# A change to a kernel

A Trainium2 kernel in raw Bass. Each change is traced through the code before it is run; then its result is given, and at the end why.

## The inputs

From the reference program:

~~~python
kernel_name = 'mk_macaron_d1_jaxref_r8_033e99'
~~~

The reference program's inputs, by name, type and shape:

~~~text
L0_attn_x: float32 [4, 1024, 128]
L0_attn_norm1_w: float32 [128]
L0_attn_in_proj_w: float32 [548, 128]
L0_attn_conv_w: float32 [288, 4]
L0_attn_conv_b: float32 [288]
L0_attn_A_log: float32 [4, 16]
L0_attn_dt_bias: float32 [4]
L0_attn_D: float32 [4]
L0_attn_out_proj_w: float32 [128, 256]
L0_attn_norm2_w: float32 [128]
L0_attn_gate_w: float32 [352, 128]
L0_attn_up_w: float32 [352, 128]
L0_attn_down_w: float32 [128, 352]
L0_ffn_sw1: float32 [128, 256]
L0_ffn_sw2: float32 [128, 256]
L0_ffn_sw3: float32 [256, 128]
L0_ffn_ew1: float32 [8, 128, 256]
L0_ffn_ew2: float32 [8, 128, 256]
L0_ffn_ew3: float32 [8, 256, 128]
L0_ffn_rw: float32 [128, 8]
L0_ffn_rb: float32 [8]
~~~

## The kernel

This version passes the check below. Parts that the changes do not touch are left out, as marked.

~~~python
import numpy as np
import concourse.bass as bass
from concourse import mybir
from contextlib import ExitStack
F32 = mybir.dt.float32
F32R = mybir.dt.float32r
U32 = mybir.dt.uint32
I16 = mybir.dt.int16
BF16 = mybir.dt.bfloat16
ALU = mybir.AluOpType
ACT = mybir.ActivationFunctionType
P = 128
TOK = 4096
BT = 512
NB = TOK // BT
TT = BT // P
HID = 256
NE = 8
NT = 2 * TOK // P + NE
NPAIR = NT // 2
STRIDE = TOK + P
DUMMY = NE * STRIDE
ROW = P + 2
# ... lines 24 to 29 stand in the diff
SQ = SEQ // BT
DI = 256
NH = 4
DH = DI // NH
DS = 16
TAPS = 4
CH = 32
CT = P // CH
CB = BT // CH
FF = 352
# ... lines 40 to 50 left out
        self.eng, self.sem, self.per, self.turn, self.k = eng, sem, per, turn, 0
# ... lines 52 to 66 left out
def macaron(nc, A, out):
    ctx = ExitStack()
    with ctx:
# ... lines 70 to 76 left out
        ys = nc.dram_tensor("ys", [2 * TOK, P], F32, kind="Internal").ap()
        x = sb("x", [P, TOK // P, P])
        ident = sb("ident", [P, P])
# ... lines 80 to 102 left out
        rw = sb("rw", [P, NE])
        rb = sb("rb", [P, TT, NE])
        iota = sb("expert_iota", [P, TT * NE])
        minus_half = sb("minus_half", [P, 4, TT])
        earlier = sb("earlier", [P, P], BF16)
        ones = sb("ones", [P, P], BF16)
# ... lines 109 to 116 left out
        rows = sb("rows", [P, TOK // P, ROW])
        y_in = (rows.rearrange("p t c -> p (t c)")[:, 0:4 * TT * 2 * P].rearrange("p (r t c) -> p r t c", r=4, t=TT),
                arena[:, 0:NB * TT * 2 * P].rearrange("p (r t c) -> p r t c", r=NB, t=TT))
        xt = sb("xt", [P, 2, BT])
# ... lines 121 to 124 left out
        logits = sb("logits", [P, TT, NE])
# ... lines 126 to 128 left out
        gap = sb("gap", [P, TOK // P])
        gap_tanh = sb("gap_tanh", [P, TOK // P])
        share = sb("share", [P, 2, TOK // P])
        hot = sb("hot", [P, 2, 2, TT * NE])
        chosen = sb("chosen", [P, 2, TT * NE], BF16)
        base = sb("base", [P, NB + 1, NE])
# ... lines 135 to 145 left out
        ps_a = ps("ps_a", [P, 2, BT])
        ps_b = ps("ps_b", [P, 2, BT])
# ... lines 148 to 153 stand in the diff
        root_a = sb("root_a", [P, 1])
# ... lines 155 to 218 left out
        block_in = [sem(f"block_in{i}") for i in range(NB)]
        shared_in = sem("shared_in")
        experts_in = [sem(f"experts_in{i}") for i in range(2)]
        experts_down_in = sem("experts_down_in")
        small_in = sem("small_in")
        fill_stored = sem("fill_stored")
        pads_stored = sem("pads_stored")
        scattered = sem("scattered")
# ... lines 227 to 230 left out
        route_const = sem("route_const")
        rank_const = sem("rank_const")
        tokens_again = sem("tokens_again")
        shared_down_ready = sem("shared_down_ready")
# ... lines 235 to 239 left out
        xt_ps_ready = sem("xt_ps_ready")
        xt_ready = sem("xt_ready")
        logits_ps_ready = sem("logits_ps_ready")
# ... lines 243 to 247 left out
        rank_read = sem("rank_read")
        pos_ready = sem("pos_ready")
        a_ps_ready = sem("a_ps_ready")
        b_ps_ready = sem("b_ps_ready")
# ... lines 252 to 254 left out
        shared_added = sem("shared_added")
# ... lines 256 to 264 left out
        hid_e_done = sem("hid_e_done")
# ... lines 266 to 269 left out
        combined = sem("combined")
# ... lines 271 to 308 left out
        ROUTE_CONST = 9
# ... lines 310 to 326 left out
        def _(sp):
            xv = A["L0_attn_x"].rearrange("b (t p) d -> p (b t) d", p=P)
            for n in range(NB):
                sp.dma_start(x[:, n * TT:(n + 1) * TT, :], xv[:, n * TT:(n + 1) * TT, :]).then_inc(block_in[n], 16)
                if n == 0:
                    sp.dma_start(rw[:, :], A["L0_ffn_rw"]).then_inc(small_in, 16)
                    sp.dma_start(rb[:, :, :], A["L0_ffn_rb"].rearrange("(a b e) -> a b e", a=1, b=1)
                                 .broadcast_to([P, TT, NE])).then_inc(small_in, 16)
                if n == 1:
                    sp.dma_start(w_shared[:, 0:HID], A["L0_ffn_sw1"]).then_inc(shared_in, 16)
                    sp.dma_start(w_shared[:, HID:2 * HID], A["L0_ffn_sw2"]).then_inc(shared_in, 16)
                    sp.dma_start(w_shared_down[:, :, :], A["L0_ffn_sw3"].rearrange("(k p) d -> p k d", p=P)).then_inc(shared_in, 16)
# ... lines 339 to 355 left out
            sp.wait_ge(route_const, ROUTE_CONST)
# ... lines 357 to 360 left out
            for call in range(2):
# ... lines 362 to 368 left out
                sp.wait_ge(scattered, 16 * 2 * TOK // P * (call + 1))
                for i in range(NT):
                    if i and i % 18 == 0:
                        at += list(table(mybir.EngineType.SP, row_at, i, 18, DUMMY))
                    if i >= XIN:
                        sp.wait_ge(t_ps_ready, call * NPAIR + (i - XIN) // 2 + 1)
                        sp.wait_ge(dest_ready, call * NPAIR + (i - XIN) // 2 + 1)
                    sp.dma_start(x_tiles[:, i % XIN, :], xs[bass.ds(at[i], P), :]).then_inc(tile_in[i % XIN], 16)
                for r in range(YRING):
                    sp.wait_ge(y_stored[r], 32 * (NPAIR // YRING) * (call + 1))
                ring = BACK[call]
                for n in range(NB):
                    if n >= ring:
                        sp.wait_ge(combined, call * NB + n - ring + 1)
                    sp.dma_start(y_in[call][:, n % ring, :, :], yv[:, n * TT:(n + 1) * TT, :]).then_inc(block_in[n], 16)
            for n in range(NB):
                sp.wait_ge(combined, NB + n + 1)
                sp.dma_start(ov[:, n * TT:(n + 1) * TT, :], x[:, n * TT:(n + 1) * TT, :]).then_inc(out_stored, 16)
            sp.wait_ge(out_stored, 16 * NB)
        def pool_mixer_const(pool):
            m = mixer_const
            pool.memset(restart[:, :, :], 1.0).then_inc(m, 1)
            pool.memset(restart_small[:, :, :], 1.0).then_inc(m, 1)
            pool.memset(causal[:, :, :, :], 1.0).then_inc(m, 1)
            pool.memset(own_head[:, :], 1.0).then_inc(m, 1)
            pool.memset(halo_zero[:, :], 0.0).then_inc(m, 1)
            pool.memset(gram[:, :, :, :, :], 0.0).then_inc(m, 1)
            pool.memset(half8[:, :], 0.5).then_inc(m, 1)
            pool.memset(phase[:, 0, 0:1], 0.0).then_inc(m, 1)
            pool.memset(pow_in[:, 0:1], float(np.e)).then_inc(m, 1)
            pool.wait_ge(col_in, 16)
            pool.tensor_scalar(pow_in[:, 1:2], col[:, C_ALOG:C_ALOG + 1], 0.5, None, ALU.mult).then_inc(m, 1)
            pool.tensor_scalar(pow_in[:, 2:3], col[:, C_ALOG:C_ALOG + 1], -0.5, None, ALU.mult).then_inc(m, 1)
            pool.wait_ge(m, 11)
            pool.memset(restart[:, :, 0:1], 0.0).then_inc(m, 1)
            pool.memset(restart_small[:, :, 0:1], 0.0).then_inc(m, 1)
            pool.affine_select(out=causal[:, :, :, :], in_=causal[:, :, :, :], compare_op=ALU.is_ge, fill=0.0, base=0,
                               pattern=[[CH, CT], [0, NH], [1, CH]], channel_multiplier=-1).then_inc(m, 1)
            pool.affine_select(out=own_head[:, :], in_=own_head[:, :], compare_op=ALU.is_ge, fill=0.0, base=0,
                               pattern=[[-CH, NH], [0, DH]], channel_multiplier=1).then_inc(m, 1)
            pool.tensor_tensor(root_a[:, :], pow_in[:, 0:1], pow_in[:, 1:2], ALU.pow).then_inc(m, 1)
            pool.tensor_tensor(root_a_inv[:, :], pow_in[:, 0:1], pow_in[:, 2:3], ALU.pow).then_inc(m, 1)
            pool.wait_ge(m, 17)
            pool.affine_select(out=own_head[:, :], in_=own_head[:, :], compare_op=ALU.is_ge, fill=0.0, base=CH - 1,
                               pattern=[[CH, NH], [0, DH]], channel_multiplier=-1).then_inc(m, 1)
        def pool_clear_features(pool):
            pool.memset(bf, 0.0).then_inc(features_clear, 1)
            pool.memset(cfx, 0.0).then_inc(features_clear, 1)
        def pool_norms(pool, b, q):
# ... lines 418 to 430 left out
            step(pool.tensor_scalar(asmall[:, 3, :], asmall[:, 2, :], RMS_EPS, None, ALU.add))
# ... lines 432 to 438 stand in the diff
                pool.tensor_tensor(bc_n[:, 1, :], bc_n[:, 0, :], half8[:, :], ALU.pow).then_inc(bc_norm_ready, 1)
            def c_places(b, q):
# ... lines 441 to 444 left out
                for h in range(NH):
                    rows = slice(h * CH, (h + 1) * CH)
                    pool.tensor_scalar(cfx[rows].rearrange("p t (j h c) -> p t j h c", j=CT, h=NH)[:, :, :, h, :],
                                       t4[rows].rearrange("p (t j c) -> p t j c", t=TT, j=CT),
# ... lines 449 to 484 left out
            def body(now, next, then):
                if then:
# ... lines 487 to 497 stand in the diff
                      allow_small_or_imprecise_dtypes=True).then_inc(route_const, 1)
            pool.iota(rows[:, :, P + 1], pattern=[[2 * P, TOK // P]], base=0, channel_multiplier=2,
                      allow_small_or_imprecise_dtypes=True).then_inc(route_const, 1)
            pool.iota(region[:, :], pattern=[[STRIDE, NE]], base=0, channel_multiplier=0,
                      allow_small_or_imprecise_dtypes=True).then_inc(route_const, 1)
            pool.iota(base[:, 0, :], pattern=[[STRIDE, NE]], base=0, channel_multiplier=0,
                      allow_small_or_imprecise_dtypes=True).then_inc(route_const, 1)
            pool.iota(tile_iota[:, :], pattern=[[1, NT]], base=0, channel_multiplier=0,
                      allow_small_or_imprecise_dtypes=True).then_inc(route_const, 1)
            pool.iota(tile_row[:, :], pattern=[[P, NT]], base=0, channel_multiplier=0,
                      allow_small_or_imprecise_dtypes=True).then_inc(route_const, 1)
            pool.memset(fill[:, 0:P], 0.0).then_inc(route_const, 1)
            pool.memset(fill[:, P:P + 1], -1.0).then_inc(route_const, 1)
            pool.memset(fill[:, P + 1:P + 2], float(4 * TOK)).then_inc(route_const, 1)
            pool.memset(ones[:, :], 1.0).then_inc(rank_const, 1)
            pool.memset(earlier[:, :], 1.0).then_inc(rank_const, 1)
            pool.wait_ge(rank_const, 2)
            pool.affine_select(out=earlier[:, :], in_=earlier[:, :], compare_op=ALU.is_gt, fill=0.0, base=0,
                               pattern=[[1, P]], channel_multiplier=-1).then_inc(rank_const, 1)
        def pool_rstd(pool, own, turn, blocks=1):
            at = slice(turn % NB, turn % NB + blocks)
            pool.wait_ge(mv_ready, turn + blocks)
            own.step(pool.tensor_scalar(var_eps[:, at, :], mv[:, at, :, 1], LN_EPS, None, ALU.add))
            own.settle()
            pool.tensor_tensor(rstd[:, at, :], var_eps[:, at, :], minus_half[:, 0:blocks, :], ALU.pow).then_inc(rstd_ready, blocks)
        def pool_scatter(pool, turn):
            n = turn % NB
            pool.wait_ge(pos_ready, turn + 1)
            for k in range(2):
                for t in range(TT):
                    pool.indirect_dma_start(xs, bass.IndirectOffsetOnAxis(pos[:, n, k * TT + t:k * TT + t + 1], 0),
                                            rows[:, n * TT + t, :], None).then_inc(scattered, 16)
        def pool_answers(pool, call, p):
            pair = call * NPAIR + p
            pool.wait_ge(dest_ready, pair + 1)
            pool.wait_ge(answer_ready, pair + 1)
            for j in range(2):
                i = 2 * p + j
# ... lines 536 to 557 stand in the diff
        def _(pool):
            own = Own(pool, own_pool)
            pool.memset(ident[:, :], 0.0).then_inc(ident_ready, 1)
            pool.memset(minus_half[:, :, :], -0.5).then_inc(ident_ready, 1)
# ... lines 562 to 570 stand in the diff
                           columns_in[:, IN_COLS - NH:].rearrange("p (h a) -> p h a", a=1).broadcast_to([P, NH, 2 * DS]),
                           ACT.Copy).then_inc(mixer_const_act, 1)
        def act_mixer(act):
# ... lines 574 to 577 left out
            def zt_copy(b, q):
# ... lines 579 to 583 left out
                own.step(act.activation(zt[:, 0:TAPS - 1], halo, ACT.Copy))
                own.settle()
                own.step(act.activation(zt[:, TAPS - 1:], pf_uz[1], ACT.Copy, scale=col[:, C_NORM1:C_NORM1 + 1]))
# ... lines 587 to 615 left out
            def theta(b, q):
# ... lines 617 to 619 left out
                act.activation(t2, t1, ACT.Copy, scale=root_a[:, :])
# ... lines 621 to 650 left out
            def tm_copy(b, q, k):
                act.wait_ge(tm_ps_ready, TT * (SQ * b + q) + k + 1)
                act.activation(tm[:, k % 2, :], pb_t[:, 0:DI + P], ACT.Copy).then_inc(tm_ready, 1)
            def mix_copy(b, q):
                n = SQ * b + q
                act.wait_ge(mix_f_ps_ready, n + 1)
                act.activation(mo, pb_ds, ACT.Copy).then_inc(mix_f_ready, 1)
            def hnt_copy(b, q):
                n = SQ * b + q
                act.wait_ge(hnt_ps_ready, n + 1)
                act.activation(hnt, pb_t, ACT.Copy, scale=col[:, C_NORM2:C_NORM2 + 1]).then_inc(hnt_ready, 1)
            def silu_gate(b, q, c):
                n = SQ * b + q
                rows = slice(0, min(P, FF - c * P))
                act.wait_ge(gate_ps_ready, FC * n + c + 1)
                act.activation(hf[rows, c, :], pb_gate[c][rows], ACT.Silu).then_inc(silu_g_done, 1)
            def ffn_copy(b, q):
                n = SQ * b + q
                act.wait_ge(ffn_ps_ready, n + 1)
                act.activation(mo, pb_down, ACT.Copy).then_inc(ffn_f_ready, 1)
            def body(now, next, then):
                if now and next:
# ... lines 673 to 678 stand in the diff
                    tm_copy(*now, 2)
# ... lines 680 to 726 left out
        def act_w_hi(act, e):
            act.wait_ge(experts_in[e // 4], 32)
# ... lines 729 to 737 stand in the diff
            if step >= 2:
                act.wait_ge(hid_done, step - 1)
            act.activation(silu_a[:, k, :], ps_a[:, k, :], ACT.Silu).then_inc(silu_done, 1)
# ... lines 741 to 743 left out
        def act_split(act, call, p):
            pair = call * NPAIR + p
# ... lines 746 to 748 left out
            act.activation(xt_hi[:, p % 2, :], ps_tr[:, p % 2, 0:2 * P], ACT.Copy).then_inc(hi_ready, 1)
        def act_silu_e(act, call, p):
            pair = call * NPAIR + p
            act.wait_ge(up_e_ps_ready, pair + 1)
            if pair >= 2:
                act.wait_ge(hid_e_done, pair - 1)
            act.activation(silu_a[:, p % 2, :].rearrange("p (j h) -> p j h", j=2), ps_pair[p % 2][:, :, 0:HID],
                           ACT.Silu).then_inc(silu_e_done, 1)
        def act_hid_t(act, call, p):
            pair = call * NPAIR + p
            act.wait_ge(ht_ps_ready, pair + 1)
# ... lines 760 to 777 stand in the diff
            for p in range(-1, NPAIR):
                if p + 1 < NPAIR:
                    act_silu_e(act, call, p + 1)
                if p >= 0:
                    act_hid_t(act, call, p)
                if p + 3 < NPAIR:
                    act_split(act, call, p + 3)
        @block.scalar
# ... lines 786 to 795 stand in the diff
                r = dve.tensor_tensor(w_tap[:, k, :], taps_in.rearrange("p (k c) -> p k c", k=TAPS)[:, k, :],
                                      columns_in[:, DI:2 * DI + 2 * DS], ALU.mult)
            r.then_inc(mixer_const_dve, 1)
# ... lines 799 to 811 left out
        def dve_mixer_norm(dve, b, q):
# ... lines 813 to 816 left out
            for t in range(TT):
# ... lines 818 to 824 stand in the diff
                owns[0].settle()
# ... lines 826 to 957 left out
            def state_update(b, q, k):
# ... lines 959 to 964 left out
                last = CT * CT + CT
# ... lines 966 to 970 left out
                dve.scalar_tensor_tensor(state[:, (k + 1) % 2, :], state[:, k % 2, :], decay[:, q, k, last:last + 1],
# ... lines 972 to 1010 left out
            def ffn_hidden(b, q, c):
                n = SQ * b + q
                rows = slice(0, min(P, FF - c * P))
# ... lines 1014 to 1017 left out
                dve.tensor_tensor(hf[rows, c, :], hf[rows, c, :], pb_up[c][rows], ALU.mult).then_inc(hf_ready, 1)
            def ffn_add(b, q):
                dve.wait_ge(ffn_t_ps_ready, SQ * b + q + 1)
# ... lines 1021 to 1026 stand in the diff
                    dve_mixer_stats(dve, *then)
                if now:
# ... lines 1029 to 1031 left out
                    bc_squares(*next)
                if now:
# ... lines 1034 to 1039 stand in the diff
                    gated_output(*now, 0)
                if next:
# ... lines 1042 to 1047 stand in the diff
                    state_update(*now, 2)
                if next:
# ... lines 1050 to 1082 left out
                if now:
                    ffn_add(*now)
# ... lines 1085 to 1100 stand in the diff
            dve.wait_ge(w_hi_ready, e + 1)
            dve.tensor_tensor(up_lo[:, e, :], w_raw[:, e, :], up_hi[:, e, :].bitcast(F32), ALU.subtract).then_inc(w_lo_ready, 1)
        def block_tiles(n):
            return slice(n * TT, (n + 1) * TT)
        def dve_stats(dve, own, turn):
            for t in range(TT):
                r = dve.bn_stats(stats[:, turn % NB, t, :], x[:, turn % NB * TT + t, :])
            own.step(r)
            own.settle()
            for t in range(TT):
                r = dve.bn_aggr(mv[:, turn % NB, t, :], stats[:, turn % NB, t, :])
            r.then_inc(mv_ready, 1)
        def dve_norm(dve, turn):
            dve.wait_ge(mv_ready, turn + 1)
            dve.wait_ge(rstd_ready, turn + 1)
            if turn == NB:
                dve.wait_ge(tokens_again, 1)
            for t in range(TT):
                at = turn % NB * TT + t
                r = dve.tensor_scalar(rows[:, at, 0:P], x[:, at, :], mv[:, turn % NB, t, 0:1], rstd[:, turn % NB, t:t + 1],
                                      ALU.subtract, ALU.mult)
            r.then_inc(rows_ready, 1)
# ... lines 1123 to 1129 stand in the diff
                r = dve.max(top[:, t, :], logits[:, t, :])
            own.step(r)
            own.settle()
            for t in range(TT):
                r = dve.max_index(top_i[:, t, :], top[:, t, :], logits[:, t, :])
            own.step(r)
            dve.tensor_tensor(gap[:, block_tiles(n)], top[:, :, 0], top[:, :, 1], ALU.subtract).then_inc(gap_ready, 1)
            own.settle()
            own.step(dve.tensor_copy(top_f[:, :, :], top_i[:, :, 0:2]))
            own.step(dve.tensor_copy(rows[:, block_tiles(n), P], top_i[:, :, 0]))
            own.settle()
            shape = [P, 2, TT, NE]
            own.step(dve.tensor_tensor(hot[:, turn % 2, :, :].rearrange("p k (t e) -> p k t e", t=TT),
                                       iota[:, :].rearrange("p (a t e) -> p a t e", a=1, t=TT).broadcast_to(shape),
                                       top_f[:, :, :].rearrange("p t (k a) -> p k t a", a=1).broadcast_to(shape),
                                       ALU.is_equal))
            own.settle()
            dve.tensor_tensor(chosen[:, turn % 2, :], hot[:, turn % 2, 0, :], hot[:, turn % 2, 1, :],
                              ALU.add).then_inc(chosen_ready, 1)
        def dve_places(dve, own, turn):
# ... lines 1150 to 1158 stand in the diff
            own.settle()
            own.step(dve.reduce_sum(pos_f[:, :], placed[:, :, :], axis=mybir.AxisListType.X))
            own.settle()
            dve.tensor_copy(pos[:, n, :], pos_f[:, :]).then_inc(pos_ready, 1)
        def dve_tiles(dve, own, call):
            dve.wait_ge(rank_read, NB * (call + 1))
            dve.tensor_copy(pad_row[:, :], base[:, NB, :]).then_inc(pads_ready, 1)
            count, steps, ends, skip = (small[:, i, :] for i in range(4))
            own.step(dve.tensor_tensor(count, base[:, NB, :], region[:, :], ALU.subtract))
# ... lines 1168 to 1189 left out
        def dve_hid(dve, turn, k):
            step = 2 * turn + k
            dve.wait_ge(silu_done, step + 1)
            dve.wait_ge(b_ps_ready, step + 1)
            if turn >= 2:
                dve.wait_ge(down_ps_ready, turn - 1)
            dve.tensor_tensor(hid[:, turn % 2, k, :], silu_a[:, k, :], ps_b[:, k, :], ALU.mult).then_inc(hid_done, 1)
        def dve_shared(dve, turn):
            n = turn % NB
            dve.wait_ge(down_ps_ready, turn + 1)
            dve.tensor_tensor(x[:, block_tiles(n), :], x[:, block_tiles(n), :],
                              ps_d.rearrange("p (t d) -> p t d", t=TT), ALU.add).then_inc(shared_added, 1)
# ... lines 1202 to 1205 left out
        def dve_split(dve, call, p):
            pair = call * NPAIR + p
# ... lines 1208 to 1216 left out
        def dve_hid_e(dve, call, p):
            pair = call * NPAIR + p
# ... lines 1219 to 1221 left out
            dve.tensor_tensor(hid[:, p % 2, 0, :].rearrange("p (j h) -> p j h", j=2),
                              silu_a[:, p % 2, :].rearrange("p (j h) -> p j h", j=2), ps_pair[p % 2][:, :, HID:],
                              ALU.mult).then_inc(hid_e_done, 1)
        def dve_answer(dve, call, p):
            pair = call * NPAIR + p
            dve.wait_ge(y_ps_ready, pair + 1)
            if p >= YRING:
                dve.wait_ge(y_stored[p % YRING], 32 * (call * (NPAIR // YRING) + p // YRING))
            dve.tensor_copy(y_out[:, p % YRING, :, :], ps_k[:, 0:2 * P].rearrange("p (j d) -> p j d", j=2)).then_inc(answer_ready, 1)
        def dve_combine(dve, own, call, n):
            dve.wait_ge(block_in[n], 16 * (call + 2))
            for k in range(2):
                for t in range(TT):
                    at = n * TT + t
                    r = dve.scalar_tensor_tensor(x[:, at, :], y_in[call][:, n % BACK[call], t, k * P:(k + 1) * P], share[:, k, at:at + 1],
                                                 x[:, at, :], ALU.mult, ALU.add)
                if k == 0:
# ... lines 1239 to 1278 stand in the diff
            for p in range(-1, NPAIR + 1):
                if p + 1 < NPAIR:
                    dve_hid_e(dve, call, p + 1)
                if p >= 1:
                    dve_answer(dve, call, p - 1)
# ... lines 1284 to 1298 stand in the diff
            pe.wait_ge(mixer_const_act, 1)
            pe.wait_ge(wm_in, 96)
        def pe_mixer(pe):
            def transposes(target, source, n=TT):
                for t in range(n):
                    r = pe.transpose(target[:, t * P:(t + 1) * P], source(t), ident[:, :])
# ... lines 1305 to 1310 left out
            def project(target, weights, taps, done):
# ... lines 1312 to 1314 left out
                r.then_inc(done, 1)
# ... lines 1316 to 1321 left out
            def project_z(b, q, k):
                if not first_block(b, q):
                    pe.wait_ge(silu_u_done, 2 * (SQ * b + q) + k + 1)
                else:
                    pe.wait_ge(answer_ready, NPAIR)
# ... lines 1327 to 1337 left out
            def bc_tokens(b, q):
                pe.wait_ge(silu_bc_done, SQ * b + q + 1)
                apart(pe)
                for t in range(TT):
                    r = pe.transpose(pf_uz[0][:, t * 2 * DS:(t + 1) * 2 * DS], bc_act[:, t * P:(t + 1) * P],
                                     ident[0:2 * DS, 0:2 * DS])
# ... lines 1344 to 1350 left out
            def token_major(b, q, k):
# ... lines 1352 to 1359 left out
                pe.transpose(pb_t[:, DI:DI + P], bf[:, k, (CT - 1) * P:CT * P], ident[:, :]).then_inc(tm_ps_ready, 1)
# ... lines 1361 to 1428 left out
                transposes(pb_o, lambda t: mo[:, t * P:(t + 1) * P]).then_inc(ffn_t_ps_ready, 1)
# ... lines 1430 to 1448 stand in the diff
                if now:
# ... lines 1450 to 1486 left out
        def pe_xt(pe, turn):
# ... lines 1488 to 1510 stand in the diff
            step = 2 * turn + k
# ... lines 1512 to 1517 stand in the diff
                      stop=True).then_inc(b_ps_ready, 1)
        def pe_down(pe, turn):
            pe.wait_ge(hid_done, 2 * turn + 2)
            after(pe, shared_added, turn)
            for t in range(TT):
                for k in range(2):
                    r = pe.matmul(ps_d[:, t * P:(t + 1) * P], hid[:, turn % 2, k, t * P:(t + 1) * P], w_shared_down[:, k, :],
                                  start=(k == 0), stop=(k == 1))
            r.then_inc(down_ps_ready, 1)
        def pe_tiles_t(pe, call, p):
            pair = call * NPAIR + p
            after(pe, lo_ready, pair - 1)
            for j in range(2):
                i = 2 * p + j
                pe.wait_ge(tile_in[i % XIN], 16 * ((call * NT + i) // XIN + 1))
                r = pe.transpose(ps_tr[:, p % 2, j * P:(j + 1) * P], x_tiles[:, i % XIN, 0:P], ident[:, :])
            r.then_inc(t_ps_ready, 1)
        def pe_up_e(pe, call, p, which):
            pair = call * NPAIR + p
            pe.wait_ge(lo_ready, pair + 1)
            after(pe, hid_e_done, pair - 1)
# ... lines 1539 to 1547 left out
        def pe_hid_t(pe, call, p):
            pair = call * NPAIR + p
            pe.wait_ge(hid_e_done, pair + 1)
            after(pe, ht_ready, pair)
            for j in range(2):
                for k in range(2):
                    at = (2 * j + k) * P
                    r = pe.transpose(ps_d[:, at:at + P], hid[:, p % 2, 0, at:at + P], ident[:, :])
            r.then_inc(ht_ps_ready, 1)
        def pe_down_e(pe, call, p, which):
            pair = call * NPAIR + p
            pe.wait_ge(ht_ready, pair + 1)
            after(pe, answer_ready, pair)
            for j in range(2):
                for k in range(2):
                    at = (2 * j + k) * P
                    r = pe.matmul(ps_k[:, j * P:(j + 1) * P], hid_t[:, p % 2, at:at + P],
# ... lines 1565 to 1595 stand in the diff
            pe_tiles_t(pe, call, 0)
            pe_tiles_t(pe, call, 1)
            for p in range(-1, NPAIR + 1):
                if p + 1 < NPAIR:
# ... lines 1600 to 1602 left out
                if 0 <= p < NPAIR:
# ... lines 1604 to 1606 left out
                if p + 3 < NPAIR:
                    pe_tiles_t(pe, call, p + 3)
# ... lines 1609 to 1618 stand in the diff
    from concourse.bass_utils import run_bass_kernel_spmd as run
# ... lines 1620 to 1651 left out
~~~

## The check

Each version is built for the chip and then run in the instruction-level simulator with its race detector on. The run must end, and the outputs must be finite and agree with the reference within bounds. A version can fail by a data race, a semaphore race, a deadlock, NaN or inf, wrong values, a read of memory that it has not written, or a refusal by the build. The simulator fills memory that was never written with NaN and refuses most reads of bytes that still belong to an earlier tile.

## Change 1, to the kernel above

~~~diff
--- before.py
+++ after.py
@@ -24,6 +24,7 @@
 XIN = 8
 YRING = 4
 BACK = (4, NB)
+LATE = 4
 LN_EPS = 1e-5
 NSEQ = 4
 SEQ = TOK // NSEQ
@@ -148,6 +149,14 @@
         ps_go = ps("ps_go", [P, 2, BT])
         ps_tr = ps("ps_tr", [P, 2, BT])
         ps_pair = (ps_a, ps_b)
+        def xt_bank(turn):
+            return ps_b[:, 0, :] if turn >= NB else ps_t
+        def logits_bank(turn):
+            return ps_a[:, 0, :] if NB <= turn < 2 * NB - 1 else ps_r
+        def rank_bank(turn):
+            if turn < NB:
+                return ps_k
+            return ps_a[:, 0, 2 * TT * NE:] if turn < 2 * NB - 1 else ps_r[:, 2 * TT * NE:]
         ps_d, ps_k = ps_go[:, 0, :], ps_go[:, 1, :]
         ps_t, ps_r = ps_tr[:, 0, :], ps_tr[:, 1, :]
         col = sb("col", [P, NCOL])
@@ -432,7 +441,7 @@
             step(pool.tensor_tensor(asmall[:, 0, :], asmall[:, 3, :], minus_half[:, 0, :], ALU.pow))
             pool.tensor_tensor(azr[:, :], arstd[:, q, :], asmall[:, 0, :], ALU.mult).then_inc(arstd_ready, 1)
             own.close()
-        def pool_mixer(pool):
+        def pool_mixer(pool, own_ffn):
             def bc_norms(b, q):
                 n = SQ * b + q
                 pool.wait_ge(bc_n2_ready, n + 1)
@@ -487,11 +496,18 @@
                     pool_norms(pool, *then)
                 if next:
                     bc_norms(*next)
+                if now and SQ * now[0] + now[1] >= 1:
+                    pool_scatter(pool, NB + SQ * now[0] + now[1] - 1)
+                if next:
                     log_refs(*next)
                 if now:
                     tail(*now)
                 if next:
                     c_places(*next)
+                if not now:
+                    pool_tokens_again(pool)
+                if now:
+                    pool_rstd(pool, own_ffn, NB + SQ * now[0] + now[1])
             in_order(pool, lambda n: pool_norms(pool, *n), body)
         def pool_route_const(pool):
             pool.iota(iota[:, :], pattern=[[0, TT], [1, NE]], base=0, channel_multiplier=0,
@@ -536,22 +552,20 @@
                 pool.indirect_dma_start(ys, bass.IndirectOffsetOnAxis(dest[:, i:i + 1], 0),
                                         y_out[:, p % YRING, j, :], None, bounds_check=2 * TOK - 1,
                                         oob_is_err=False).then_inc(y_stored[p % YRING], 16)
-        def pool_ffn(pool, own, call):
-            if call:
-                pool.wait_ge(combined, NB)
-                pool.iota(rows[:, :, P + 1], pattern=[[2 * P, TOK // P]], base=0, channel_multiplier=2,
-                          allow_small_or_imprecise_dtypes=True).then_inc(tokens_again, 1)
+        def pool_route(pool, own):
             for n in range(4):
-                pool_rstd(pool, own, call * NB + n)
-                if call == 0 and n == 0:
+                pool_rstd(pool, own, n)
+                if n == 0:
                     pool_route_const(pool)
             for n in range(NB):
-                pool_scatter(pool, call * NB + n)
+                pool_scatter(pool, n)
                 if n == 0:
-                    pool_rstd(pool, own, call * NB + 4, 4)
-            if call == 0:
-                pool_clear_features(pool)
-                pool_mixer_const(pool)
+                    pool_rstd(pool, own, 4, 4)
+        def pool_tokens_again(pool):
+            pool.wait_ge(combined, NB)
+            pool.iota(rows[:, :, P + 1], pattern=[[2 * P, TOK // P]], base=0, channel_multiplier=2,
+                      allow_small_or_imprecise_dtypes=True).then_inc(tokens_again, 1)
+        def pool_experts(pool, call):
             for p in range(NPAIR):
                 pool_answers(pool, call, p)
         @block.gpsimd
@@ -562,9 +576,13 @@
             pool.wait_ge(ident_ready, 2)
             pool.affine_select(out=ident[:, :], in_=ident[:, :], compare_op=ALU.not_equal, fill=1.0, base=0,
                                pattern=[[-1, P]], channel_multiplier=1).then_inc(ident_ready, 1)
-            pool_ffn(pool, own, 0)
-            pool_mixer(pool)
-            pool_ffn(pool, own, 1)
+            pool_route(pool, own)
+            pool_clear_features(pool)
+            pool_mixer_const(pool)
+            pool_experts(pool, 0)
+            pool_mixer(pool, own)
+            pool_scatter(pool, 2 * NB - 1)
+            pool_experts(pool, 1)
         def act_mixer_const(act):
             act.wait_ge(conv_in, 32)
             act.activation(w_dt.rearrange("p (h c) -> p h c", h=NH),
@@ -673,6 +691,8 @@
                     dt_parts(*next)
                 if now:
                     tm_copy(*now, 1)
+                if now and SQ * now[0] + now[1] >= 1:
+                    act_xt(act, NB + SQ * now[0] + now[1] - 1)
                 if now and next:
                     softplus(*next)
                 if now:
@@ -729,9 +749,17 @@
             act.activation(up_hi[:, e, :], w_raw[:, e, :], ACT.Copy).then_inc(w_hi_ready, 1)
         def act_xt(act, turn):
             act.wait_ge(xt_ps_ready, turn + 1)
-            if turn >= 2:
+            if 2 <= turn < NB:
                 act.wait_ge(b_ps_ready, 2 * (turn - 1))
-            act.activation(xt[:, turn % 2, :], ps_t, ACT.Copy).then_inc(xt_ready, 1)
+            if turn >= NB:
+                act.wait_ge(logits_ps_ready, turn - 1)
+            act.activation(xt[:, turn % 2, :], xt_bank(turn), ACT.Copy).then_inc(xt_ready, 1)
+        def act_xt_again(act, n):
+            act.wait_ge(xt_ps_ready, 2 * NB + n + 1)
+            act.wait_ge(logits_ps_ready, 2 * NB)
+            if n >= 2:
+                act.wait_ge(b_ps_ready, 2 * (NB + n - 1))
+            act.activation(xt[:, n % 2, :], ps_t, ACT.Copy).then_inc(xt_ready, 1)
         def act_silu(act, turn, k):
             step = 2 * turn + k
             act.wait_ge(a_ps_ready, step + 1)
@@ -760,18 +788,23 @@
             if pair >= 2:
                 act.wait_ge(y_ps_ready, pair - 1)
             act.activation(hid_t[:, p % 2, :], ps_d, ACT.Copy).then_inc(ht_ready, 1)
-        def act_ffn(act, call):
-            act_xt(act, call * NB)
+        def act_route(act):
+            act_xt(act, 0)
             for n in range(NB):
-                turn = call * NB + n
-                act_silu(act, turn, 0)
+                act_silu(act, n, 0)
                 if n + 1 < NB:
-                    act_xt(act, turn + 1)
-                act_silu(act, turn, 1)
-                if call == 0:
-                    act_w_hi(act, n)
-            if call == 0:
-                act_mixer_const(act)
+                    act_xt(act, n + 1)
+                act_silu(act, n, 1)
+                act_w_hi(act, n)
+            act_mixer_const(act)
+        def act_shared(act, start, end):
+            act_xt_again(act, start)
+            for n in range(start, end):
+                act_silu(act, NB + n, 0)
+                if n + 1 < end:
+                    act_xt_again(act, n + 1)
+                act_silu(act, NB + n, 1)
+        def act_experts(act, call):
             act_tanh(act, call)
             act_split(act, call, 0)
             act_split(act, call, 1)
@@ -786,10 +819,15 @@
         def _(act):
             act.wait_ge(shared_in, 48)
             act.activation(w_shared_down[:, :, :], w_shared_down[:, :, :], ACT.Copy, scale=0.5).then_inc(shared_down_ready, 1)
-            act_ffn(act, 0)
+            act_route(act)
+            act_experts(act, 0)
             act.wait_ge(mixer_const, MIXER_CONST)
             act_mixer(act)
-            act_ffn(act, 1)
+            act_xt(act, 2 * NB - 1)
+            act_shared(act, 0, LATE)
+            act_experts(act, 1)
+            act.wait_ge(hid_e_done, 2 * NPAIR)
+            act_shared(act, LATE, NB)
         def dve_mixer_const(dve):
             dve.wait_ge(conv_in, 32)
             for k in range(TAPS):
@@ -818,7 +856,7 @@
                 r = dve.tensor_scalar(zn[:, t, :], x_tile(b, q, t), amv[:, q, t, 0:1], azr[:, t:t + 1],
                                       ALU.subtract, ALU.mult)
             r.then_inc(zn_ready, 1)
-        def dve_mixer(dve, combine):
+        def dve_mixer(dve, own):
             owns = [None]
             def step(instruction):
                 owns[0].step(instruction)
@@ -1021,6 +1059,10 @@
                 dve.tensor_tensor(x_block(b, q), x_block(b, q), pb_o.rearrange("p (t d) -> p t d", t=TT),
                                   ALU.add).then_inc(mixer_done, 1)
             def body(now, next, then):
+                routed = now and SQ * now[0] + now[1] >= 1
+                turn = NB + SQ * now[0] + now[1] - 1 if now else 0
+                if routed:
+                    dve_norm(dve, turn)
                 if now:
                     gram_copy(*now, 1)
                 if then:
@@ -1034,6 +1076,8 @@
                     gram_copy(*now, 2)
                     state_update(*now, 1)
                     outputs(*now, 0)
+                if routed:
+                    dve_route(dve, own, turn)
                 if then:
                     dve_mixer_norm(dve, *then)
                 if now:
@@ -1042,6 +1086,8 @@
                     bc_normed(*next)
                 if now:
                     gram_copy(*now, 3)
+                if routed:
+                    dve_places(dve, own, turn)
                 if next:
                     theta_max(*next)
                 if now:
@@ -1085,16 +1131,20 @@
                 if next:
                     c_relative(*next)
                     h_start(*next)
+                if now:
+                    n = SQ * now[0] + now[1]
+                    dve.wait_ge(mixer_done, n + 1)
+                    dve_stats(dve, own, NB + n)
             def enter(n):
                 dve.wait_ge(mixer_const, MIXER_CONST)
-                combine(0)
+                dve_combine(dve, own, 0, 0)
                 dve.wait_ge(combined, 1)
                 dve_mixer_stats(dve, *n)
-                combine(1)
-                combine(2)
+                dve_combine(dve, own, 0, 1)
+                dve_combine(dve, own, 0, 2)
                 dve_mixer_norm(dve, *n)
                 for m in range(3, NB):
-                    combine(m)
+                    dve_combine(dve, own, 0, m)
                 dve.wait_ge(combined, NB)
             in_order(dve, enter, body)
         def dve_w_lo(dve, e):
@@ -1123,7 +1173,7 @@
         def dve_route(dve, own, turn):
             n = turn % NB
             dve.wait_ge(logits_ps_ready, turn + 1)
-            dve.tensor_tensor(logits[:, :, :], ps_r[:, 0:TT * NE].rearrange("p (t e) -> p t e", t=TT), rb[:, :, :],
+            dve.tensor_tensor(logits[:, :, :], logits_bank(turn)[:, 0:TT * NE].rearrange("p (t e) -> p t e", t=TT), rb[:, :, :],
                               ALU.add).then_inc(logits_read, 1)
             dve.wait_ge(logits_read, turn + 1)
             for t in range(TT):
@@ -1150,9 +1200,9 @@
             n = turn % NB
             dve.wait_ge(rank_ps_ready, turn + 1)
             own.step(dve.tensor_tensor(place[:, :].rearrange("p (t e) -> p t e", t=TT),
-                                       ps_k[:, 0:TT * NE].rearrange("p (t e) -> p t e", t=TT),
+                                       rank_bank(turn)[:, 0:TT * NE].rearrange("p (t e) -> p t e", t=TT),
                                        base[:, n:n + 1, :].broadcast_to([P, TT, NE]), ALU.add))
-            dve.tensor_tensor(base[:, n + 1, :], base[:, n, :], ps_k[:, TT * NE:TT * NE + NE], ALU.add).then_inc(rank_read, 1)
+            dve.tensor_tensor(base[:, n + 1, :], base[:, n, :], rank_bank(turn)[:, TT * NE:TT * NE + NE], ALU.add).then_inc(rank_read, 1)
             own.settle()
             own.step(dve.tensor_tensor(placed[:, :, :].rearrange("p (k t) e -> p k (t e)", k=2), hot[:, turn % 2, :, :],
                                        place[:, :].rearrange("p (a c) -> p a c", a=1).broadcast_to([P, 2, TT * NE]), ALU.mult))
@@ -1239,40 +1289,46 @@
                     own.step(r)
                     own.settle()
             r.then_inc(combined, 1)
-        def dve_ffn(dve, own, call):
-            first = call * NB
+        def dve_route_all(dve, own):
             for n in range(4):
-                if call == 0:
-                    dve.wait_ge(block_in[n], 16)
-                dve_stats(dve, own, first + n)
+                dve.wait_ge(block_in[n], 16)
+                dve_stats(dve, own, n)
                 if n < 2:
-                    dve_norm(dve, first + n)
-            if call == 0:
-                dve.wait_ge(small_in, 32)
-                dve.wait_ge(route_const, ROUTE_CONST)
-            dve_route(dve, own, first)
+                    dve_norm(dve, n)
+            dve.wait_ge(small_in, 32)
+            dve.wait_ge(route_const, ROUTE_CONST)
+            dve_route(dve, own, 0)
             for n in range(NB):
-                turn = first + n
-                dve_hid(dve, turn, 0)
+                dve_hid(dve, n, 0)
                 if n:
-                    dve_shared(dve, turn - 1)
+                    dve_shared(dve, n - 1)
                 if n + 2 < NB:
-                    dve_norm(dve, turn + 2)
-                dve_hid(dve, turn, 1)
+                    dve_norm(dve, n + 2)
+                dve_hid(dve, n, 1)
                 if n + 1 < NB:
-                    dve_route(dve, own, turn + 1)
-                dve_places(dve, own, turn)
+                    dve_route(dve, own, n + 1)
+                dve_places(dve, own, n)
                 if n == 0:
                     for m in range(4, NB):
-                        if call == 0:
-                            dve.wait_ge(block_in[m], 16)
-                        dve_stats(dve, own, first + m)
-                if call == 0:
-                    dve_w_lo(dve, n)
-            dve_tiles(dve, own, call)
-            dve_shared(dve, first + NB - 1)
-            if call == 0:
-                dve_mixer_const(dve)
+                        dve.wait_ge(block_in[m], 16)
+                        dve_stats(dve, own, m)
+                dve_w_lo(dve, n)
+            dve_tiles(dve, own, 0)
+            dve_shared(dve, NB - 1)
+            dve_mixer_const(dve)
+        def dve_route_last(dve, own):
+            last = 2 * NB - 1
+            dve_norm(dve, last)
+            dve_route(dve, own, last)
+            dve_places(dve, own, last)
+            dve_tiles(dve, own, 1)
+            for n in range(LATE):
+                dve_hid(dve, NB + n, 0)
+                if n:
+                    dve_shared(dve, NB + n - 1)
+                dve_hid(dve, NB + n, 1)
+            dve_shared(dve, NB + LATE - 1)
+        def dve_experts(dve, own, call):
             dve_gates(dve, own, call)
             dve_split(dve, call, 0)
             dve_split(dve, call, 1)
@@ -1284,15 +1340,29 @@
                 if p + 3 < NPAIR:
                     dve_split(dve, call, p + 3)
             own.settle()
+        def dve_finish(dve, own):
+            done = 0
+            for n in range(LATE, NB):
+                dve_hid(dve, NB + n, 0)
+                if n > LATE:
+                    dve_shared(dve, NB + n - 1)
+                dve_hid(dve, NB + n, 1)
+                for m in range(done, n - LATE):
+                    dve_combine(dve, own, 1, m)
+                done = n - LATE
+            for m in range(done, NB):
+                if m == NB - 2:
+                    dve_shared(dve, 2 * NB - 1)
+                dve_combine(dve, own, 1, m)
         @block.vector
         def _(dve):
             own = Own(dve, own_dve)
-            dve_ffn(dve, own, 0)
-            dve_mixer(dve, lambda n: dve_combine(dve, own, 0, n))
-            dve.wait_ge(mixer_done, NB)
-            dve_ffn(dve, own, 1)
-            for n in range(NB):
-                dve_combine(dve, own, 1, n)
+            dve_route_all(dve, own)
+            dve_experts(dve, own, 0)
+            dve_mixer(dve, own)
+            dve_route_last(dve, own)
+            dve_experts(dve, own, 1)
+            dve_finish(dve, own)
         def pe_mixer_const(pe):
             pe.wait_ge(mixer_const, MIXER_CONST)
             pe.wait_ge(mixer_const_dve, 1)
@@ -1430,19 +1500,31 @@
             def body(now, next, then):
                 if now and next:
                     bc_tokens(*next)
+                routed = now and SQ * now[0] + now[1] >= 1
+                turn = NB + SQ * now[0] + now[1] - 1 if now else 0
                 if now:
                     token_major(*now, 1)
                     make_gram(*now, 1)
+                if routed:
+                    pe_xt(pe, turn)
+                if now:
                     outputs(*now, 0)
                     token_major(*now, 2)
                     make_gram(*now, 2)
+                if routed:
+                    pe_logits(pe, turn)
+                if now:
                     outputs(*now, 1)
                     token_major(*now, 3)
                     make_gram(*now, 3)
                     outputs(*now, 2)
+                if routed:
+                    pe_rank(pe, turn)
                 if then:
                     pre(*then)
                 if next:
+                    if routed:
+                        pe.wait_ge(rank_read, turn + 1)
                     bc_features(*next)
                 if then:
                     project_u(*then, 0)
@@ -1488,23 +1570,30 @@
             pe.wait_ge(rows_ready, turn + 1)
             after(pe, xt_ready, turn)
             for t in range(TT):
-                r = pe.transpose(ps_t[:, t * P:(t + 1) * P], rows[:, turn % NB * TT + t, 0:P], ident[:, :])
+                r = pe.transpose(xt_bank(turn)[:, t * P:(t + 1) * P], rows[:, turn % NB * TT + t, 0:P], ident[:, :])
+            r.then_inc(xt_ps_ready, 1)
+        def pe_xt_again(pe, n):
+            pe.wait_ge(xt_ready, 2 * NB + n)
+            for t in range(TT):
+                r = pe.transpose(ps_t[:, t * P:(t + 1) * P], rows[:, n * TT + t, 0:P], ident[:, :])
             r.then_inc(xt_ps_ready, 1)
         def pe_logits(pe, turn):
             pe.wait_ge(xt_ready, turn + 1)
             after(pe, logits_read, turn)
             for t in range(TT):
-                r = pe.matmul(ps_r[:, t * NE:(t + 1) * NE], xt[:, turn % 2, t * P:(t + 1) * P], rw[:, :], start=True, stop=True)
+                r = pe.matmul(logits_bank(turn)[:, t * NE:(t + 1) * NE], xt[:, turn % 2, t * P:(t + 1) * P], rw[:, :],
+                              start=True, stop=True)
             r.then_inc(logits_ps_ready, 1)
         def pe_rank(pe, turn):
             pe.wait_ge(chosen_ready, turn + 1)
             after(pe, rank_read, turn)
             m = chosen[:, turn % 2, :]
-            pe.matmul(ps_k[:, 0:TT * NE], earlier[:, :], m, start=True, stop=False)
+            ps_rank = rank_bank(turn)
+            pe.matmul(ps_rank[:, 0:TT * NE], earlier[:, :], m, start=True, stop=False)
             for t in range(1, TT):
-                pe.matmul(ps_k[:, t * NE:TT * NE], ones[:, :], m[:, 0:(TT - t) * NE], start=False, stop=(t == TT - 1))
+                pe.matmul(ps_rank[:, t * NE:TT * NE], ones[:, :], m[:, 0:(TT - t) * NE], start=False, stop=(t == TT - 1))
             for t in range(TT):
-                r = pe.matmul(ps_k[:, TT * NE:TT * NE + NE], ones[:, :], m[:, t * NE:(t + 1) * NE],
+                r = pe.matmul(ps_rank[:, TT * NE:TT * NE + NE], ones[:, :], m[:, t * NE:(t + 1) * NE],
                               start=(t == 0), stop=(t == TT - 1))
             r.then_inc(rank_ps_ready, 1)
         def pe_up(pe, turn, k):
@@ -1512,6 +1601,8 @@
             if step >= 2:
                 pe.wait_ge(silu_done, step - 1)
                 pe.wait_ge(hid_done, step - 1)
+            if turn >= NB:
+                pe.wait_ge(xt_ready, turn + NB + 1)
             pe.matmul(ps_a[:, k, :], w_shared[:, k * P:(k + 1) * P], xt[:, turn % 2, :], start=True,
                       stop=True).then_inc(a_ps_ready, 1)
             pe.matmul(ps_b[:, k, :], w_shared[:, HID + k * P:HID + (k + 1) * P], xt[:, turn % 2, :], start=True,
@@ -1565,31 +1656,44 @@
                                   w_down_e[:, bass.ds(which[2 * p + j], 1), k, :].rearrange("p a d -> p (a d)"),
                                   start=(k == 0), stop=(k == 1))
             r.then_inc(y_ps_ready, 1)
-        def pe_ffn(pe, call):
-            first = call * NB
-            pe_xt(pe, first)
-            if call == 0:
-                pe.wait_ge(small_in, 32)
-            pe_logits(pe, first)
-            if call == 0:
-                pe.wait_ge(shared_in, 48)
-                pe.wait_ge(rank_const, 3)
-                pe.wait_ge(shared_down_ready, 1)
+        def pe_route(pe):
+            pe_xt(pe, 0)
+            pe.wait_ge(small_in, 32)
+            pe_logits(pe, 0)
+            pe.wait_ge(shared_in, 48)
+            pe.wait_ge(rank_const, 3)
+            pe.wait_ge(shared_down_ready, 1)
             for n in range(NB):
-                turn = first + n
-                pe_up(pe, turn, 0)
+                pe_up(pe, n, 0)
                 if n:
-                    pe_down(pe, turn - 1)
+                    pe_down(pe, n - 1)
                 if n + 1 < NB:
-                    pe_xt(pe, turn + 1)
-                pe_up(pe, turn, 1)
+                    pe_xt(pe, n + 1)
+                pe_up(pe, n, 1)
                 if n + 1 < NB:
-                    pe_logits(pe, turn + 1)
-                pe_rank(pe, turn)
-            pe_down(pe, first + NB - 1)
+                    pe_logits(pe, n + 1)
+                pe_rank(pe, n)
+            pe_down(pe, NB - 1)
+        def pe_route_last(pe):
+            last = 2 * NB - 1
+            pe_xt(pe, last)
+            pe_logits(pe, last)
+            pe_xt_again(pe, 0)
+            pe_rank(pe, last)
+            pe_shared(pe, 0, LATE)
+        def pe_shared(pe, start, end):
+            for n in range(start, end):
+                pe_up(pe, NB + n, 0)
+                if n > start:
+                    pe_down(pe, NB + n - 1)
+                if n + 1 < end:
+                    pe_xt_again(pe, n + 1)
+                pe_up(pe, NB + n, 1)
+            pe_down(pe, NB + end - 1)
+        def pe_experts(pe, call):
             pe.wait_ge(which_ready, call + 1)
             which = list(table(mybir.EngineType.PE, tile_w, 0, 18, NE - 1))
-            pe.wait_ge(shared_added, first + NB)
+            pe.wait_ge(shared_added, NB + call * LATE)
             if call == 0:
                 pe.wait_ge(w_lo_ready, NE)
                 pe.wait_ge(experts_down_in, 16 * NE)
@@ -1609,10 +1713,14 @@
         @block.tensor
         def _(pe):
             pe.wait_ge(ident_ready, 3)
-            pe_ffn(pe, 0)
+            pe_route(pe)
+            pe_experts(pe, 0)
             pe_mixer_const(pe)
             pe_mixer(pe)
-            pe_ffn(pe, 1)
+            pe_route_last(pe)
+            pe_experts(pe, 1)
+            pe_xt_again(pe, LATE)
+            pe_shared(pe, LATE, NB)
 _OUT_SHAPE = (NSEQ, SEQ, P)
 def kernel(**inputs):
     import concourse.bacc as bacc
~~~

### Trace

1. Hunks in order.
- `LATE = 4`.
- `xt_bank`, `logits_bank`, `rank_bank`: turns 8..15 transpose into `ps_b[:,0]`; turns 8..14 put logits and rank in `ps_a[:,0]` (columns 0:32, 64:104); turn 15 uses `ps_r` for both.
- Pool: scatter of turn 7+n and rstd of turn 8+n inside the mixer body; `pool_tokens_again` in the `not now` body; the last scatter after the mixer.
- ACT: `act_xt` in the mixer; `act_xt_again`, `act_shared(0,4)` before experts 1, `act_shared(4,8)` after `hid_e_done >= 2*NPAIR`.
- DVE: norm, route, places in the mixer; stats after `mixer_done`; `dve_route_last`, `dve_finish`.
- PE: `pe_xt`, `pe_logits`, `pe_rank` in the mixer; `pe_xt_again`; `pe_up` waits `xt_ready`; `shared_added >= NB + call*LATE`.

2. Counts. NB=8, NT=72, NPAIR=36. `xt_ps_ready` takes 8 + 8 + 8 increments. `pe_xt_again(n)` waits `xt_ready >= 16+n`, the copy before it; `act_xt_again(n)` waits `xt_ps_ready >= 17+n`. `pe_up(8+n)` waits `xt_ready >= 17+n`, its own copy. `act_xt_again(n>=2)` waits `b_ps_ready >= 2*(7+n)`: for n=2 that is 18, both ups of turn 8, the last readers of `xt[:,0]`. `act_xt_again(0/1)` waits `logits_ps_ready >= 16`, so logits of turn 15 have read `xt[:,1]`. `act_xt(turn>=8)` waits logits of turn-2, the same slot. The counts agree.

3. Deadlock in the mixer? Body n (block n, turn 7+n): DVE norm waits `rstd_ready >= 8+n`, raised at the end of Pool body n-1 after `mv_ready`, raised at the end of DVE body n-1. Pool's scatter waits `pos_ready`, from `dve_places`, which precedes `theta_max(next)`; Pool has already issued `pool_norms` and `bc_norms`, which DVE needs before that. PE `pe_rank` comes after `outputs(*now, 2)`, while DVE's `state_update(*now, 2)` comes after `dve_places`. Does `outputs(2)` need that update? It reads the state entering chunk group 2, which `state_update(1)` writes; the waits themselves are left out. `pe_xt_again(0)` before `pe_rank(15)` needs only `act_xt(15)`. No cycle shows.

4. PSUM aliasing in the mixer. The mapping of `pf_uz`, `pb_t`, `pb_o`, `pb_ds`, `pb_gate` onto the eight banks is left out, so conflicts with `ps_a[:,0]` and `ps_b[:,0]` cannot be traced. The added `pe.wait_ge(rank_read, turn + 1)` guards `bc_features` and everything after it; `pre(*then)` precedes that wait. Turn 15: `pe_rank` writes `ps_r[:,64:]` after `chosen_ready 16`, which follows `logits_read 16`; `pe_xt_again(0)` writes `ps_t`, a different bank. Each `start=True` clears bits only after the earlier group ended; logits data stay.

5. `pe_xt(15)` writes `ps_b[:,0]`; the next writer `pe_up(8,0)` waits `xt_ready >= 17`, past the copy of turn 15. It writes `ps_a[:,0]` after `pe_rank(15)`, whose `after(rank_read, 15)` covers places of turn 14. Closed by that wait.

6. Entry to experts 1. PE waits `shared_added >= 12`; `dve_shared(11)` follows `down_ps_ready 12`, so `hid`, `ps_a`, `ps_b`, `ps_d`, `silu_a` are free. `pe_tiles_t(1,0)` writes `ps_tr[:,0]`: its last reader `act_xt_again(3)` raised `xt_ready 20`, awaited by `pe_up(11)`. `ps_tr[:,1]`: places 15 precede `dve_shared(11)` through `own.settle`. `base[:,8]` is rewritten in places 15, long after `dve_tiles(0)`.

7. The late shared blocks after experts 1. `pe_xt_again(4)` writes `ps_t`, slot p=34 of `ps_tr`; `pe_up_e(34)` waited `lo_ready 71`, which by the reuse wait in `pe_tiles_t` covers the readers. `pe_up(12,0)` writes `ps_a[:,0]`, `ps_b[:,0]`; `ps_pair[1]=ps_b` was last read by `dve_hid_e(35)`, and `pe_hid_t(35)` waited `hid_e_done 72`. `act_silu(12,0)` writes `silu_a` after the new `hid_e_done >= 72` wait. `dve_hid(12,k)` writes `hid[:,0,k]`, of which `pe_hid_t(34)` reads k=0; it waits `b_ps_ready 25`, from a later PE instruction. The Trainium skill, "TensorE: Matmul & The Clock Gate", states matmuls end in program order, so that read is over. `pe_down(12)` writes `ps_d`, last read by `act_hid_t(35)`; `pe_down_e(35)` waited `ht_ready 72`. All closed.

8. `rows` against `y_in`. `y_in[0]` aliases `rows`, `y_in[1]` aliases `arena`. So the late `pe_xt_again(4..7)` reads of `rows` do not meet the call-1 loads. In the mixer, `dve_norm(8)` writes `rows` after `enter` waited `combined >= 8` and after `tokens_again`; scatter 8 follows the iota through `pos_ready`, reached via that wait. What else lives in `arena` is left out; `w_shared` is loaded on its own and the call-1 loads follow `y_stored`.

9. `x` ordering on DVE. `dve_shared(8+n)` adds into block n; norm and stats of that block were read earlier with settles between. `dve_finish`: n=4: hid only, done=0. n=5: shared 12 (block 4), hid(13,1), combine 0. n=6: shared 13 (block 5), combine 1. n=7: hid(15,0), shared 14 (block 6), hid(15,1), combine 2; done=3. Tail: combine 3, 4, 5, then at m=6 `dve_shared(15)` (block 7), combine 6, combine 7. Every block gets its shared add once, before its combine.

10. Is each shared write ordered before the combine's read of the same block? `dve_shared` increments only `shared_added`; DVE never waits on it in `dve_finish`. The Trainium skill, "VectorE: DVE Perf Modes", warns that a same-engine read-after-write is not safe without a semaphore or an intervening op. The order comes from `own.settle()` in `dve_combine`: a wait on a later DVE instruction's completion. Block 4: settle in combine 0 follows shared 12. Block 5: settle in combine 1. Block 6: settle in combine 2. Block 7: `dve_shared(15)`, then combine 6 issues four k=0 ops, `own.step(r)`, `own.settle()`, then k=1, then combine 7 reads block 7. The placement at `NB - 2` puts a settle between them. Blocks 0..3 are covered by the `own.settle()` ending `dve_experts`. The Trainium skill, "PSUM — Partial Sum Buffer", calls the VectorE queue strict FIFO; that a later completion implies the earlier one rests on this.

11. Final stores: SP waits `combined >= 9+n`; combines run in order 0..7, each after its shared add. `pe_down(15)` waits `shared_added 15` and `hid_done 32`, both raised in n=7, so `dve_shared(15)` is not stuck. `block_in[n] >= 48` depends on `y_stored`, which `pool_answers` raises after `dve_answer`, earlier on DVE.

12. `own` shared between route code and mixer: `owns[0]` is a separate object; `own` counts stay sequential on one queue. `xt`, `logits`, `hot`, `chosen` are separate tensors; `hid`, `silu_a` are untouched in the mixer by the new code. `gap` is rewritten at turn 8, after `act_tanh(0)` and the combines. No new SBUF or PSUM space; operands keep engines and dtypes.

13. Weighing. No printed line gives a certain fault. The riskiest new access is the mixer's use of `ps_a[:,0]` and `ps_b[:,0]` beside unseen aliases, closed as far as printed by `pe.wait_ge(rank_read, turn + 1)`; a bank race there is the possible failure, a deadlock through `outputs(2)` second. The forecast is a pass.

Verdict before the run: it passes the check (chance of passing: 62 in 100).

### Result

The version failed with a data race.

~~~text
RaceCondition: Serialization hazard (Pool instruction with Q7 core 2 reading SBUF partitions 32-47 then Pool instruction with Q7 core 0 reading SBUF partitions 32-47): the earlier instruction completes at semaphore $116 >= 1152 and engine Pool has only waited for $116 >= 1024 when the current instruction issues; two Q7 cores both reading, or both writing, the same 16 SBUF partitions at the same time can corrupt data and hang the Pool engine (seen on trn2 hardware). Make the Pool engine wait for the earlier instruction's completion before it issues the current one.
Earlier instruction:
I-2235 :  PL DMACopy out=[dt.float32@xs_set:[[130, 33920], [1, 130]]] in=[dt.float32@rows_set+390:[[4160, 128], [1, 130]], dt.uint32@pos_set+7:[[64, 128], [1, 1]], R[Pool_last_index_2233]] queue=qPoolDynamic mode=Copy oob_is_err=True cce_op=AluOpType.bypass single_packet=False ant_dge_precooked=False  update:S[scattered]+=16
Current instruction:
I-2264 :  PL TensorScalarPtr out=[dt.float32@cfx_set+65568:[[2048, 32], [128, 16], [1, 32]]] in=[dt.float32@arena_set+298083:[[9219, 32], [1, 512]], 1, 0] op0=AluOpType.mult reverse0=False op1=AluOpType.add reverse1=False apply_transpose=False is_tensor_scalar_addr=False is_scalar_tensor_tensor=False is_tensor_tensor_scan=False negate_second_output=False  update:S[m_cfx]++1
~~~

## Trying a fix

I-2235 is the last of eight indirect DMAs in `pool_scatter(pool, NB)`: its index is `pos` column 7, and turns 0 to 8 add 9*8*16 = 1152 to `scattered`. I-2264 is the `pool.tensor_scalar` of `c_places`, on 32 partitions. The message names partitions 32-47 for both: core 2 reads them for the DMA; cores count from the operand's start, so core 0 reads them for `h = 1`. Pool is known to have reached only 1024, turns 0 to 7. The change set this off with `pool_scatter` before `c_places(*next)` in one body. A repair can put the turn's full count between them. The best place is just before `c_places`, sparing `log_refs` and `tail`, which passed. Bodies 1 to 6 share the slip; body 7 has no `next`, and only DMAs follow its `tail` and rstd.

~~~diff
--- before.py
+++ after.py
@@ -504,4 +504,6 @@
                     tail(*now)
                 if next:
+                    if now and SQ * now[0] + now[1] >= 1:
+                        pool.wait_ge(scattered, 16 * 2 * TT * (NB + SQ * now[0] + now[1]))
                     c_places(*next)
                 if not now:
~~~

In body 1 the wait asks for 16*8*9 = 1152, the message's count, and each later body adds 128, so every scatter ends before the offset reads. Those DMAs are already issued and wait on nothing later, so no cycle arises; further increments follow the wait in Pool order. No space is added. The remaining risk is a fault hidden behind this one, above all the mixer's left-out PSUM aliases beside `ps_a` and `ps_b`, or `arena` under the late blocks. Chance of passing: 72 in 100.

The patched version passed the check.

The run confirms the forecast: the report is gone, no deadlock appears and no hidden fault follows; the patched version was not run on a chip. The wait cures the fault in bodies 1 to 6 and keeps routing inside the mixer. It gives up the overlap of a turn's scatter with `c_places`. That `log_refs` and `tail` need no such wait rests on the simulator's silence, since their bodies are left out.

## Why change 1 failed

The deciding rule comes from the message: two Q7 cores must not both read, or both write, the same 16 partitions at the same time, even where the instructions share no tensor. Before the change no scatter ran inside the mixer. Call 0's had completed, likely known to Pool through SP's wait on `scattered` and `answer_ready`, and call 1's were issued after the mixer. The message reports corruption and hangs seen on trn2 hardware.

The trace in hindsight. No step checked the moved scatter against the Pool compute that follows it. Step 3 visited it only for deadlock: "Pool's scatter waits `pos_ready`, from `dve_places`"; step 8 checked only its order after the iota. Neither asked what an indirect DMA still in flight means for later Pool compute on other tensors. `c_places` runs on `rows = slice(h * CH, (h + 1) * CH)`, starting at partitions 0, 32, 64 and 96, and no printed Pool line of the failing version waits on `scattered`. Step 13's "No printed line gives a certain fault" is false by the message's rule. Its two suspects, the `ps_a`/`ps_b` aliasing and the `outputs(2)` deadlock, stand unchanged in the patched version, which passed. In step 7, k=1 waits `b_ps_ready` 26, not 25.

To carry over. When a change puts a Pool indirect DMA among Pool compute instructions, work out which Q7 core serves which partitions in each, counting a compute instruction's cores from its operand's start partition. Where two different cores would both read, or both write, the same 16 partitions, Pool must know that the earlier instruction has completed before it issues the later one, by its own wait or an explicit drain, or through another engine's wait, even where the two share no tensor. For a DMA that means its full completion count.
